# A change to a kernel

A Trainium2 kernel in raw Bass. Each change is traced through the code before it is run; then its result is given, and at the end why.

## The inputs

The reference program's inputs, by name, type and shape:

~~~text
L0_attn_hidden_states: float32 [8, 256, 256]
L0_attn_w_qkv: float32 [256, 768]
L0_attn_b_qkv: float32 [768]
L0_attn_w_proj: float32 [256, 256]
L0_attn_b_proj: float32 [256]
L0_ffn_router_w: float32 [256, 64]
L0_ffn_router_bias: float32 [64]
L0_ffn_wg: float32 [64, 256, 64]
L0_ffn_wu: float32 [64, 256, 64]
L0_ffn_wd: float32 [64, 64, 256]
L0_ffn_swg: float32 [2, 256, 256]
L0_ffn_swu: float32 [2, 256, 256]
L0_ffn_swd: float32 [2, 256, 256]
L1_attn_W_in: float32 [9248, 256]
L1_attn_conv_w: float32 [512, 1, 4]
L1_attn_conv_b: float32 [512]
L1_attn_A_log: float32 [32]
L1_attn_D_param: float32 [512]
L1_attn_dt_bias: float32 [32]
L1_attn_W_out: float32 [256, 512]
L1_ffn_W0: float32 [1024, 256]
L1_ffn_bias0: float32 [1024]
L1_ffn_W1: float32 [256, 1024]
L1_ffn_bias1: float32 [256]
~~~

## The kernel

This version passes the check below. Parts that the changes do not touch are left out, as marked.

~~~python
from contextlib import ExitStack
import concourse.bass as bass
from concourse import mybir
F32 = mybir.dt.float32
F32R = mybir.dt.float32r
BF16 = mybir.dt.bfloat16
F16 = mybir.dt.float16
ALU = mybir.AluOpType
ACT = mybir.ActivationFunctionType
AX = mybir.AxisListType
P = 128
D = 256
KD = D // P
B, S = 8, 256
NT = B * S // P
TOK = B * S
EPS = 1e-5
NH, HD = 16, 16
NE, FE, TOPK = 64, 64, 4
ROUTED = NE * FE // P
SHARED = 4
WBLK = 3 * D
BIG = 3.0e38
SH, SHD, SN = 32, 16, 128
DI = SH * SHD
NC = DI // P
CHUNK = 512
# ... lines 28 to 39 left out
        for sem in self.held[self.bank]:
# ... lines 41 to 46 left out
    def sem(self, name):
        self.count += 1
        held = self.held[self.bank]
        held.append(self.nc.alloc_semaphore(f"{name}_{self.count}", num=BANKS[self.bank][len(held)]))
        return held[-1]
# ... lines 52 to 55 left out
        def sb(name, shape, dt=F32):
            self.count += 1
            return ctx.enter_context(self.nc.sbuf_tensor(f"{name}_{self.count}", shape, dt))
# ... lines 59 to 83 left out
STACK = SHIFT + PARTS
# ... lines 85 to 87 left out
def stage_front(chip, x, xh, xl, ident, blank, vpad, qk_dram, stack, consts, ins):
    nc = chip.nc
    chip.next_stage()
    NB = 2 * KD
    STEPS = NCH * NB
    PARTBUFS = 3
    with ExitStack() as ctx:
        sb, pb = chip.memory(ctx)
# ... lines 96 to 98 left out
        negmean, var, rstd, shift = (sb(n, [P, NT]) for n in ("negmean", "var", "rstd", "shift"))
# ... lines 100 to 112 left out
        x_in = [chip.sem("x_in") for _ in range(NCH)]
        chain, pool_link = chip.sem("norm_chain"), chip.sem("pool_link")
        var_ready, rstd_ready = chip.sem("var_ready"), chip.sem("rstd_ready")
        ident_in = chip.sem("ident_in")
        xn_ready, xn_turned = chip.sem("xn_ready"), chip.sem("xn_turned")
        hi_ready, lo_ready = chip.sem("hi_ready"), chip.sem("lo_ready")
        loaded, raw_loaded, split_done = chip.sem("loaded"), chip.sem("raw_loaded"), chip.sem("split_done")
        bias_ready = chip.sem("bias_ready")
        qk_done, qk_whole, qk_rest = chip.sem("qk_done"), chip.sem("qk_whole"), chip.sem("qk_rest")
        qk_mid, qk_parts = chip.sem("qk_mid"), chip.sem("qk_parts")
        qk_stored = [chip.sem("qk_stored") for _ in range(PARTBUFS)]
        v_done, v_out, gaps_set = chip.sem("v_done"), chip.sem("v_out"), chip.sem("gaps_set")
        def tiles(g):
            return slice(g * FRONT, (g + 1) * FRONT)
        def split_order(n):
            return (0, 1, 2) if n % NB < KD else (2, 1, 0)
        def stored_until(n):
            return (n // PARTBUFS + 1) * len(RUNS) * 16
        with nc.Block() as block:
            @block.sync
            def _(sp):
                sp.dma_start(x[:, tiles(0), :], ins["x"][:, tiles(0), :]).then_inc(x_in[0], 16)
                sp.dma_start(ident[:], ins["ident"]).then_inc(ident_in, 16)
                sp.dma_start(wraw[:], ins["wqkv"]).then_inc(raw_loaded, 16)
                sp.dma_start(bqk[:], ins["bqk"]).then_inc(loaded, 16)
                sp.dma_start(bv[:], ins["bv"]).then_inc(loaded, 16)
# ... lines 139 to 145 stand in the diff
                    sp.wait_ge(qk_parts, n + 1)
                    side, k = blk // KD, blk % KD
                    for run in RUNS:
                        r, z, at = run[side]
                        sp.dma_start(qk_dram[side, k, r:z, :, c * CHUNK:(c + 1) * CHUNK]
                                     .rearrange("r p t -> p r t"),
                                     parts[:, n % PARTBUFS, at:at + z - r, :]).then_inc(qk_stored[n % PARTBUFS], 16)
                    if n == NB + 1:
                        for m in range(NB - PARTBUFS, NB):
                            sp.wait_ge(qk_stored[m % PARTBUFS], stored_until(m))
                        for u in range(FIRST_UNITS):
                            load_stack(sp, qk_dram, stack, consts["in_loaded"], u)
                for m in range(STEPS - PARTBUFS, STEPS):
                    sp.wait_ge(qk_stored[m % PARTBUFS], stored_until(m))
            @block.gpsimd
            def _(pool):
                chip.clear_old()
                link = linker(pool, pool_link)
                def deviations(g):
                    pool.wait_ge(var_ready, g + 1)
                    link(nc.gpsimd.tensor_tensor(rstd[:, tiles(g)], var[:, tiles(g)], power[:, tiles(g)], ALU.pow))
                    nc.gpsimd.tensor_tensor(shift[:, tiles(g)], negmean[:, tiles(g)], rstd[:, tiles(g)],
                                            ALU.mult).then_inc(rstd_ready, 1)
                def gaps(c):
                    pairs = vpad[:, tiles(c), :].rearrange("p t (a z) -> p t a z", z=2 * VW)
                    nc.gpsimd.memset(pairs[:, :, :, HD:HD + VW], 0.0).then_inc(gaps_set, 1)
                def lowest(n):
                    _, mid, low = (parts[:, n % PARTBUFS, m, :] for m in split_order(n))
                    pool.wait_ge(qk_mid, n + 1)
                    nc.gpsimd.tensor_tensor(low, rest[:, n % 2, :], mid, ALU.subtract).then_inc(qk_parts, 1)
# ... lines 176 to 229 left out
            def _(act):
                def normal(g):
                    act.wait_ge(rstd_ready, g + 1)
                    for b in range(g * FSEQS, (g + 1) * FSEQS):
                        if b >= 2:
                            act.wait_ge(xn_turned, b - 1)
                        for i in range(2):
                            t = 2 * b + i
                            last = nc.scalar.activation(xn[:, b % 2, i, :], x[:, t, :], ACT.Identity,
                                                        bias=shift[:, t:t + 1], scale=rstd[:, t:t + 1])
                        last.then_inc(xn_ready, 1)
                def high_part(g):
                    for b in range(g * FSEQS, (g + 1) * FSEQS):
                        act.wait_ge(xn_turned, b + 1)
                        nc.scalar.activation(xh[:, :, b * S:(b + 1) * S], turned[b % 2][:],
                                             ACT.Copy).then_inc(hi_ready, 1)
                def take(n):
# ... lines 247 to 252 left out
                    form = dict(bias=bqk_s[:, blk:blk + 1], scale=1.0 / HD if blk < KD else 1.0)
                    nc.scalar.activation(whole[:, n % 2, :], pq[n % 3][:], ACT.Identity, **form)
                    nc.scalar.activation(parts[:, n % PARTBUFS, split_order(n)[0], :], pq[n % 3][:], ACT.Identity,
                                         **form).then_inc(qk_whole, 1)
# ... lines 257 to 267 left out
            def _(dve):
# ... lines 269 to 319 left out
                dve.wait_ge(loaded, 32)
# ... lines 321 to 327 left out
                        if blk == 2 and c + 1 < NCH:
                            low_parts(c + 1)
                        keep(n)
                        if blk == 0 and c + 2 < NCH:
                            statistics(c + 2)
HALF = NH // 2
UNITS = 2 * B
QUADS = 4
HEADS = [2 * g + odd for odd in range(2) for g in range(QUADS)]
ROOM = 6
LEAD = 2
FIRST_UNITS = 4
HELD = 8
S_BANKS, T_BANKS = 2, 3
LAG_PV, AT_TURN, AT_NORM, AT_PROJ, AT_ADD = 2, 0, 3, 5, 6
def load_stack(sp, qk_dram, stack, in_loaded, u):
    seq, k = u // 2, u % 2
    for side in range(2):
        src = qk_dram[side, k, :, :, seq * S:(seq + 1) * S]
        sp.dma_start(stack[0:ALIBI, u % ROOM, side, :, :],
                     src.rearrange("r (c j) l -> (r c) j l", c=HD)).then_inc(in_loaded[u % ROOM], 16)
FILL_FIRST, FILL_AT = 7, 4
def stage_attention(chip, vpad, qk_dram, stack, consts, y, ident, fill, ins):
    nc = chip.nc
    chip.next_stage()
    STEPS = UNITS * HALF
# ... lines 354 to 363 stand in the diff
        probT = sb("probT", [P, HELD, 3 * P])
        rinv = sb("rinv", [P, S])
        oT = sb("oT", [P, 2, KD, S])
        ps = [pb(f"ps{n}", [P, 512]) for n in range(S_BANKS)]
        pst = [pb(f"pst{n}", [P, 512]) for n in range(T_BANKS)]
        po = [pb(f"po{n}", [P, 2, S]) for n in range(2)]
        misc = pb("misc", [P, 512])
        ones_set = chip.sem("ones_set")
# ... lines 372 to 378 stand in the diff
        projected, y_ready = chip.sem("projected"), chip.sem("y_ready")
        def head(n):
            return n // HALF, HEADS[n % HALF]
        with nc.Block() as block:
            @block.sync
            def _(sp):
                def load(u):
                    if u >= ROOM:
                        sp.wait_ge(turned, (u - ROOM + 1) * HALF)
                    load_stack(sp, qk_dram, stack, in_loaded, u)
                def place(u):
                    sp.wait_ge(max_split, u + 1)
                    for part in range(PARTS):
                        row = stack[SHIFT + part:SHIFT + part + 1, u % ROOM, 0, :, :]
                        sp.dma_start(row.rearrange("p j (t l) -> p (j t) l", l=P),
                                     short[:, part, :]).then_inc(shift_loaded[u % 2], 16)
                for u in range(LEAD):
                    place(u)
                for u in range(UNITS):
                    if u + FIRST_UNITS < UNITS:
                        load(u + FIRST_UNITS)
                    if FILL_AT <= u < FILL_AT + FILL_FIRST:
                        fill(sp, u - FILL_AT)
                    if u + LEAD < UNITS:
                        place(u + LEAD)
            @block.gpsimd
            def _(pool):
                chip.clear_old()
                nc.gpsimd.memset(ones[:], 0.0).then_inc(ones_set, 1)
                pool.wait_ge(ones_set, 1)
                for odd in range(2):
                    last = nc.gpsimd.memset(ones[:, odd, odd * HD:(odd + 1) * HD], 1.0)
                last.then_inc(ones_set, 1)
                link = linker(pool, split_link)
                for u in range(UNITS):
                    pool.wait_ge(shift_out, u + 1)
                    if u:
                        pool.wait_ge(shift_loaded[(u - 1) % 2], ((u - 1) // 2 + 1) * PARTS * 16)
                    link(nc.gpsimd.tensor_copy(short[:, 0, :], shift[:]))
                    link(nc.gpsimd.tensor_tensor(left[:], shift[:], short[:, 0, :], ALU.subtract))
                    link(nc.gpsimd.tensor_copy(short[:, 1, :], left[:]))
                    nc.gpsimd.tensor_tensor(short[:, 2, :], left[:], short[:, 1, :], ALU.subtract
# ... lines 421 to 427 stand in the diff
                    if n % HALF == 0:
                        pe.wait_ge(in_loaded[u % ROOM], (u // ROOM + 1) * LOADS * 16)
                    if n >= S_BANKS:
# ... lines 431 to 440 stand in the diff
                    if n % HALF == 0:
                        pe.wait_ge(shift_loaded[u % 2], (u // 2 + 1) * PARTS * 16)
                    if n >= T_BANKS:
                        pe.wait_ge(exped, n - T_BANKS + 1)
# ... lines 445 to 455 stand in the diff
                    seq, k = u // 2, u % 2
                    pe.wait_ge(exped, n + 1)
                    if not odd and u >= 2:
                        pe.wait_ge(normed, u - 1)
                    for m, (lo, col) in enumerate(((0, 0), (P, S))):
                        for side in range(2):
                            for g in range(QUADS):
                                h = k * HALF + 2 * g + odd
                                left_side = (vpad[:, 2 * seq + m, h * VW:(h + 1) * VW], ones[:, odd, :])[side]
                                last = nc.tensor.matmul(
                                    po[u % 2][g * VW:(g + 1) * VW, side, lo:S], left_side,
                                    probT[:, (n - QUADS + 1 + g) % HELD, col:col + S - lo],
                                    start=(not odd and m == 0 and side == 0), stop=(odd == 1 and m == 1),
# ... lines 469 to 481 stand in the diff
                    pe.wait_ge(shift_out, min(2 * seq + 4, UNITS))
                    for t in range(2):
                        for k in range(KD):
                            last = nc.tensor.matmul(misc[:, t * D:(t + 1) * D], oT[:, seq % 2, k, t * P:(t + 1) * P],
                                                    wproj[:, k, :], start=(k == 0), stop=(k == KD - 1),
                                                    skip_group_check=True)
                    last.then_inc(projected, 1)
                for i in range(-LEAD * HALF, STEPS + HALF):
                    n = i + LEAD * HALF
                    if n < STEPS:
                        scores(n)
                    if 0 <= i < STEPS:
                        scores_turned(i)
                    if n % HALF == AT_TURN and 0 < n <= STEPS:
                        turn(n // HALF - 1)
                    if i - LAG_PV >= 0 and (i - LAG_PV) % QUADS == QUADS - 1 and i - LAG_PV < STEPS:
                        values(i - LAG_PV)
                    if i % HALF == AT_PROJ and i >= 2 * HALF and i // HALF % 2 == 0:
                        project(i // HALF // 2 - 1)
            @block.scalar
            def _(act):
                def hand_over(u):
# ... lines 504 to 510 stand in the diff
                        act.wait_ge(pv_done, n // QUADS - 1)
                    nc.scalar.activation(probT[:, n % HELD, :], pst[n % T_BANKS][:, 0:3 * P], ACT.Exp
                                         ).then_inc(exped, 1)
                for i in range(-LEAD * HALF, STEPS):
                    n = i + LEAD * HALF
                    if i >= 0:
                        weigh(i)
                    if n % HALF == AT_TURN and 0 < n <= STEPS:
                        hand_over(n // HALF - 1)
            @block.vector
            def _(dve):
                def maxima(n):
# ... lines 523 to 539 stand in the diff
                        if u:
                            dve.wait_ge(normed, u)
                    cols = slice(half * P, (half + 1) * P)
                    nc.vector.reciprocal(rinv[:, cols], po[u % 2][:, 1, cols]).then_inc(inverted, 1)
                def normalise(u):
                    dve.wait_ge(inverted, 2 * u + 2)
                    nc.vector.tensor_tensor(oT[:, u // 2 % 2, u % 2, :], po[u % 2][:, 0, :], rinv[:],
                                            ALU.mult).then_inc(normed, 1)
                def add(seq):
                    dve.wait_ge(projected, seq + 1)
# ... lines 550 to 562 stand in the diff
                        normalise(i // HALF - 1)
                    if i % HALF == AT_ADD and i >= 2 * HALF and i // HALF % 2 == 0:
                        add(i // HALF // 2 - 1)
OVER = NE
SLOT_TILES = NE + OVER
SLOT_ROWS = SLOT_TILES * P
BLANK = 8
BLANKS = SLOT_TILES // BLANK
QUAD = 4
NQ = SLOT_TILES // QUAD
COPIES = 3 * QUAD
DEEP = 3
WEXP = D + P
U32 = mybir.dt.uint32
I32 = mybir.dt.int32
def stage_moe(chip, x, y, ident, xs, xs_clear, fill, ys, t, ins):
    with ExitStack() as room:
        sb, _ = chip.memory(room)
        xh, xl = (sb(name, [P, KD, TOK], F32R) for name in ("xh", "xl"))
        rows = sb("rows", [P, NT, D])
        stage_route(chip, x, rows, xh, xl, y, ident, xs, xs_clear, fill, t, ins)
    with ExitStack() as room:
        sb, _ = chip.memory(room)
        weights = sb("weights", [P, NE, WEXP])
        stage_slots(chip, ident, xs, ys, weights, t, ins)
def stage_route(chip, x, rows, xh, xl, y, ident, xs, xs_clear, fill, t, ins):
    nc = chip.nc
    chip.next_stage()
    TB = 8
    WBLK = 3 * D
    STEPS = SHARED * NCH
    slots, share, owner = t["slots"], t["share"], t["owner"]
    with ExitStack() as ctx:
        sb, pb = chip.memory(ctx)
# ... lines 597 to 622 left out
        negmean, var, rstd, shift = (sb(n, [P, 2, NT]) for n in ("negmean", "var", "rstd", "shift"))
        before = sb("before", [P, NE])
# ... lines 625 to 634 left out
        ps = [pb(f"ranks{n}", [P, TB, NE]) for n in range(2)]
# ... lines 636 to 641 left out
        loaded, chain, pool_link = chip.sem("loaded"), chip.sem("router_chain"), chip.sem("pool_link")
# ... lines 643 to 658 left out
        with nc.Block() as block:
            @block.sync
            def _(sp):
                for dst, src in ((wraw, "router_w"), (bias, "router_b"), (sums, "sums"), (places, "places")):
                    sp.dma_start(dst[:], ins[src]).then_inc(loaded, 16)
# ... lines 664 to 668 left out
            def _(pool):
# ... lines 670 to 674 left out
                def deviations(kind, g):
                    pool.wait_ge(var_ready, kind * NCH + g + 1)
                    link(nc.gpsimd.tensor_tensor(rstd[:, kind, tiles(g)], var[:, kind, tiles(g)], power[:], ALU.pow))
                    nc.gpsimd.tensor_tensor(shift[:, kind, tiles(g)], negmean[:, kind, tiles(g)],
# ... lines 679 to 702 left out
            def _(pe):
# ... lines 704 to 725 left out
                def count(g):
                    for j in range(g * TPC, (g + 1) * TPC):
                        last = nc.tensor.matmul(pn[:, 0:NE], sums[:, 1, :], chosen[:, j, :], start=(j == 0),
                                                stop=(j == NT - 1), skip_group_check=True)
                    if g == NCH - 1:
                        last.then_inc(counted, 1)
                def rank(g):
                    n = g * TPC // TB
                    at = g * TPC % TB
                    last = nc.tensor.matmul(ps[n][:, at:at + TPC, :], sums[:, 0, :], chosen[:, tiles(g), :],
                                            start=(g == 0), stop=False, skip_group_check=True)
                    for j in range(g * TPC, (g + 1) * TPC):
                        for n in range(2):
                            to = max(j + 1 - n * TB, 0)
                            if to < TB:
                                last = nc.tensor.matmul(ps[n][:, to:, :], sums[:, 1, :],
                                                        chosen[:, j:j + 1, :].broadcast_to([P, TB - to, NE]),
                                                        start=(j == 0 and n == 1), stop=(j == (n + 1) * TB - 2),
                                                        skip_group_check=True)
# ... lines 745 to 765 left out
                def down(c, s):
# ... lines 767 to 769 left out
                    for i in range(TPC):
                        for m, (a, w) in enumerate(((hh, sh), (hh, sl), (hl, sh))):
                            last = nc.tensor.matmul(acc[i // 2][:, i % 2, :], a[:, s % 2, i * P:(i + 1) * P],
                                                    w[:, s, 2 * D:3 * D], start=(s == 0 and m == 0 and i % 2 == 0),
                                                    stop=(s == SHARED - 1 and m == 2), skip_group_check=True)
# ... lines 775 to 790 left out
                nc.tensor.matmul(pn[0:1, 2 * P:3 * P], own[:, 0:1], ident[:], start=True, stop=True,
                                 skip_group_check=True).then_inc(owner_turned, 1)
                down(NCH - 1, SHARED - 1)
            @block.scalar
            def _(act):
                def scaled(dst, src, kind, i):
                    return nc.scalar.activation(dst, src, ACT.Identity, bias=shift[:, kind, i:i + 1],
                                                scale=rstd[:, kind, i:i + 1])
                def high_part(b):
                    act.wait_ge(xn_turned, b + 1)
                    nc.scalar.activation(xh[:, :, b * S:(b + 1) * S], turned[b % len(turned)],
                                         ACT.Copy).then_inc(hi_ready, 1)
# ... lines 803 to 815 left out
                def take(c):
                    act.wait_ge(down_done, (c + 1) * SHARED)
                    for n in range(2):
                        last = nc.scalar.activation(y[:, c * TPC + 2 * n:c * TPC + 2 * n + 2, :], acc[n][:], ACT.Copy)
                    last.then_inc(y_out, 1)
                for n in range(STEPS):
# ... lines 822 to 828 left out
                    nc.scalar.activation(hh[:, n % 2, :], prod[:, n % 2, :], ACT.Copy).then_inc(hi_done, 1)
# ... lines 830 to 836 left out
            def _(dve):
                link = linker(dve, chain)
                def statistics(src, kind, g):
                    for i in range(g * TPC, (g + 1) * TPC):
                        last = nc.vector.bn_stats(stats[:, kind, i, :], src[:, i, :])
# ... lines 842 to 863 left out
                def choose(g):
# ... lines 865 to 871 left out
                    for i in range(g * TPC, (g + 1) * TPC):
                        last = nc.vector.match_replace(left[:, i, :], best[:, i, :], ranked[:, i, :], -BIG)
# ... lines 874 to 889 left out
                def find_slots(g):
                    n = g * TPC // TB
                    at = g * TPC % TB
                    ranks, part = ps[n][:, at:at + TPC, :], tiles(g)
# ... lines 894 to 917 left out
                def find_owners():
                    link(nc.vector.tensor_scalar(before[:], until, places[:, 2 * NE:], None, ALU.is_le))
                    link(nc.vector.tensor_reduce(own[:, 1:2], before[:], AX.X, ALU.add))
# ... lines 921 to 936 left out
                dve.wait_ge(loaded, 64)
# ... lines 938 to 941 left out
                nc.vector.memset(ranked[:, :, NE:], BIG)
# ... lines 943 to 964 left out
                link(nc.vector.tensor_reduce(top[:], logit[:], AX.X, ALU.max))
# ... lines 966 to 970 left out
                link(nc.vector.tensor_reduce(total[:], expd[:], AX.X, ALU.add))
                link(nc.vector.reciprocal(inv[:], total[:]))
                link(nc.vector.tensor_tensor(expd[:], expd[:], inv[:].unsqueeze(2).broadcast_to([P, NT, NE]), ALU.mult))
                for n in range(3, STEPS):
                    step(n)
                    k = n - 3
                    if k < TOPK:
# ... lines 978 to 980 left out
                        link(nc.vector.tensor_reduce(share[:, :, k], moved[:], AX.X, ALU.add))
                dve.wait_ge(owner_turned, 1)
                nc.vector.tensor_copy(owner[:], pn[0:1, 2 * P:3 * P]).then_inc(owner_out, 1)
def stage_slots(chip, ident, xs, ys, weights, t, ins):
# ... lines 985 to 987 left out
    with ExitStack() as ctx:
        sb, pb = chip.memory(ctx)
# ... lines 990 to 997 left out
        py = [[pb(f"py{n}{k}", [P, QUAD, P]) for k in range(KD)] for n in range(2)]
# ... lines 999 to 1008 left out
        with nc.Block() as block:
# ... lines 1010 to 1097 left out
            def _(act):
                def copy(g):
# ... lines 1100 to 1102 left out
                    nc.scalar.activation(xT[:, g % 2, 0:2, :], pt[0][:], ACT.Copy).then_inc(copied[0], 1)
                copy(0)
                for g in range(NQ + 1):
# ... lines 1106 to 1112 left out
                    if g >= 1:
# ... lines 1114 to 1116 left out
                        nc.scalar.activation(yg[:, (g - 1) % 2, :, 0:P], py[(g - 1) % 2][0][:],
                                             ACT.Copy).then_inc(y_out[0], 1)
# ... lines 1119 to 1142 left out
TAPS = 4
# ... lines 1144 to 1148 left out
MID_KINDS = 2
OF_Y, OF_X = range(MID_KINDS)
def stage_mid(chip, x, y, xh, xl, ys, moe, t, ident, ins):
# ... lines 1152 to 1155 left out
    with ExitStack() as ctx:
        sb, pb = chip.memory(ctx)
# ... lines 1158 to 1161 left out
        negmean, var, rstd, shift = (sb(n, [P, MID_KINDS, NT]) for n in ("negmean", "var", "rstd", "shift"))
# ... lines 1163 to 1190 left out
        loaded, raw_loaded, split_done = chip.sem("loaded"), chip.sem("raw_loaded"), chip.sem("split_done")
# ... lines 1192 to 1209 left out
        with nc.Block() as block:
            @block.sync
            def _(sp):
                sp.dma_start(wraw[:], ins["w_in"]).then_inc(raw_loaded, 16)
                for dst, src in ((tri, "tri"), (chan, "chan"), (dt_bias, "dt_bias"), (rate, "rate_log")):
                    sp.dma_start(dst[:], ins[src]).then_inc(loaded, 16)
# ... lines 1216 to 1234 left out
            def _(pool):
# ... lines 1236 to 1245 left out
                def deviations(kind, g):
                    pool.wait_ge(var_ready, MID_KINDS * g + kind + 1)
                    link(nc.gpsimd.tensor_tensor(rstd[:, kind, tiles(g)], var[:, kind, tiles(g)], power[:], ALU.pow))
                    nc.gpsimd.tensor_tensor(shift[:, kind, tiles(g)], negmean[:, kind, tiles(g)],
# ... lines 1250 to 1338 left out
            def _(act):
                def scaled(dst, src, kind, i):
                    return nc.scalar.activation(dst, src, ACT.Identity, bias=shift[:, kind, i:i + 1],
                                                scale=rstd[:, kind, i:i + 1])
# ... lines 1343 to 1352 left out
                def high_part(g):
                    for b in range(2 * g, 2 * g + 2):
                        act.wait_ge(xn_turned, b + 1)
                        nc.scalar.activation(xh[:, :, b * S:(b + 1) * S], turned[b % 2][:],
                                             ACT.Copy).then_inc(hi_ready, 1)
                def take(c, some):
                    for n in some:
                        blk = order(c)[n]
                        act.wait_ge(proj_done, c * CB_IN + n + 1)
                        src = pin[n % 3]
                        halves = src[:].rearrange("p (b s) -> p b s", s=S)
                        if blk < NC:
                            if c:
                                act.wait_ge(silu_done, (c - 1) * NC + blk + 1)
                            nc.scalar.activation(pad[:, blk, :, TAPS - 1:], halves, ACT.Copy)
                            last = nc.scalar.activation(conv[:, blk, :, :], halves, ACT.Identity,
                                                        bias=chan[:, blk, TAPS:TAPS + 1],
                                                        scale=chan[:, blk, TAPS - 1:TAPS])
                        elif blk < 2 * NC:
# ... lines 1372 to 1375 left out
                            last = nc.scalar.activation(gate[:, v % 2, :], src[:], ACT.Silu)
                        else:
                            last = nc.scalar.activation(z[:, c * CHUNK:(c + 1) * CHUNK], src[0:SH, :], ACT.Identity,
# ... lines 1379 to 1388 left out
                def values(c, v):
                    act.wait_ge(val_turned, c * NC + v + 1)
                    nc.scalar.activation(val[:, v, c * TPC:(c + 1) * TPC, :],
                                         pv[v % 2][:].rearrange("p (t n) -> p t n", n=P), ACT.Copy).then_inc(val_out, 1)
                act.wait_ge(loaded, CONSTS * 16)
# ... lines 1394 to 1416 left out
                link(nc.scalar.activation(flat(soft[:]), flat(soft[:]), ACT.Exp, scale=-1.0))
# ... lines 1418 to 1429 left out
            def _(dve):
# ... lines 1431 to 1443 left out
                def statistics(src, kind, g):
                    for i in range(g * TPC, (g + 1) * TPC):
                        last = nc.vector.bn_stats(stats[:, kind, i, :], src[:, i, :])
# ... lines 1447 to 1468 left out
                def convolve(c, first):
                    n = c * CONVS + first * (TAPS - 1)
                    dve.wait_ge(taken, taken_by(c, first + 1))
                    for k in range(TAPS - 2, -1, -1):
                        for v in (first, first + 1):
                            if k < TAPS - 2:
                                dve.wait_ge(conv_link, n - 1)
                            dst = conv[:, v, :, :]
                            nc.vector.scalar_tensor_tensor(dst, pad[:, v, :, k:k + S], chan[:, v, k:k + 1], dst,
# ... lines 1478 to 1484 left out
                dve.wait_ge(loaded, CONSTS * 16)
# ... lines 1486 to 1514 left out
        sb, _ = chip.memory(outer)
# ... lines 1516 to 1533 left out
KEEP = GROUPS + 2
# ... lines 1535 to 1537 left out
def stage_ssm_heads(chip, x, xh, xl, y, t, ins):
# ... lines 1539 to 1545 left out
    with ExitStack() as ctx:
        sb, pb = chip.memory(ctx)
# ... lines 1548 to 1550 left out
        mask = sb("mask", [P, P])
# ... lines 1552 to 1555 left out
        masked = sb("masked", [P, 2, CHUNK])
# ... lines 1557 to 1568 left out
        py = [pb(f"py{n}", [P, CHUNK]) for n in range(2)]
        pstate = pb("pstate", [P, B * SHD])
        psum = pcb + py
        loaded = chip.sem("loaded")
# ... lines 1573 to 1595 left out
        with nc.Block() as block:
            @block.sync
            def _(sp):
# ... lines 1599 to 1614 left out
                sp.dma_start(mask[:], ins["mask_turned"][:, 0:P]).then_inc(loaded, 16)
                sp.dma_start(skip[:], ins["skip"]).then_inc(loaded, 16)
# ... lines 1617 to 1676 left out
            def _(pe):
# ... lines 1678 to 1715 left out
                def outputs(n):
# ... lines 1717 to 1725 left out
                    for i in range(TPC):
                        for g in range(GROUPS):
                            last = nc.tensor.matmul(
# ... lines 1729 to 1731 left out
                                start=(not odd and i == 0), stop=(odd == 1), skip_group_check=True)
                    for q in range(BPC):
                        at = (c * BPC + q) * 2 * SHD
                        for g in range(GROUPS):
                            head = b * PER + ORDER[odd * GROUPS + g]
                            last = nc.tensor.matmul(
                                bank[g * 32:(g + 1) * 32, q * S + P:(q + 1) * S],
                                sums(head)[:, at:at + 2 * SHD], cS[:, (n - GROUPS + 1 + g) % KEEP, q, :],
                                start=False, stop=(odd == 1), skip_group_check=True)
# ... lines 1741 to 1762 left out
            def _(act):
                nc.scalar.activation(flat(rest[:]), flat(rest[:]), ACT.Exp).then_inc(rest_out, 1)
                def decays(n):
# ... lines 1766 to 1771 left out
                    for i in range(TPC):
                        o = slice(i * P, (i + 1) * P)
                        last = nc.scalar.activation(decay[:, n % 2, o], masked[:, n % 2, o], ACT.Exp,
# ... lines 1775 to 1779 left out
                for q in range(B):
# ... lines 1781 to 1783 left out
                    src = psum[n % len(psum)][:].rearrange("p (h d) -> p h d", d=SHD)
                    nc.scalar.activation(early[:, :, at], src[:, 0:EARLY, :], ACT.Copy)
                    nc.scalar.activation(late[:, :, at], src[:, EARLY:SH, :], ACT.Copy).then_inc(sums_out[0], 1)
                for n in range(HEAD_STEPS):
# ... lines 1788 to 1791 left out
                    nc.scalar.activation(bT[:, n % 2, :], pbT[:], ACT.Copy).then_inc(b_out, 1)
            @block.vector
            def _(dve):
                def decayed_values(q):
                    if q >= KEEP:
                        dve.wait_ge(summed, (q - KEEP + 1) * KD)
                    dst = mixT[:, q % KEEP, :].rearrange("p (v h d) -> p v h d", v=NC, d=SHD)
                    src = val[:, :, 2 * q, :].rearrange("p v (h d) -> p v h d", d=SHD)
                    by = rest[:, q, :].rearrange("p (v h) -> p v h", v=NC)
                    nc.vector.tensor_tensor(dst, src, by.unsqueeze(3).broadcast_to([P, NC, PER, SHD]),
                                            ALU.mult).then_inc(decayed, 1)
                def keep_sums(q):
# ... lines 1804 to 1806 left out
                    src = psum[n % len(psum)][:].rearrange("p (h d) -> p h d", d=SHD)
                    nc.vector.tensor_copy(early[:, :, at], src[:, 0:EARLY, :])
                    nc.vector.tensor_copy(late[:, :, at], src[:, EARLY:SH, :]).then_inc(sums_out[1], 1)
# ... lines 1810 to 1818 left out
                def mask_row(n):
# ... lines 1820 to 1822 left out
                    nc.vector.tensor_tensor(masked[:, n % 2, :].rearrange("p (i l) -> p i l", l=P),
                                            cumrow[:, n % CUMS, :].rearrange("p (i l) -> p i l", l=P),
                                            mask[:].unsqueeze(1).broadcast_to([P, TPC, P]), ALU.add
# ... lines 1826 to 1858 left out
                dve.wait_ge(loaded, 32)
# ... lines 1860 to 1877 left out
BACK_KINDS = 3
LN_Y, LN_X, LN_END = range(BACK_KINDS)
def stage_back(chip, t, x, y, xh, ident, ins):
# ... lines 1881 to 1886 left out
    with ExitStack() as ctx:
        sb, pb = chip.memory(ctx)
# ... lines 1889 to 1900 left out
        negmean, var, rstd, shift = (sb(n, [P, BACK_KINDS, NT]) for n in ("negmean", "var", "rstd", "shift"))
# ... lines 1902 to 1907 left out
        out_loaded, loaded = chip.sem("out_loaded"), chip.sem("loaded")
# ... lines 1909 to 1927 left out
        with nc.Block() as block:
            @block.sync
            def _(sp):
# ... lines 1931 to 1934 left out
                sp.dma_start(bias0[:], ins["ffn_b0"]).then_inc(loaded, 16)
                sp.dma_start(bias1[:], ins["ffn_b1"]).then_inc(loaded, 16)
# ... lines 1937 to 1941 left out
            def _(pool):
# ... lines 1943 to 1945 left out
                for kind, g in order:
                    pool.wait_ge(var_ready, until(kind, g))
                    link(nc.gpsimd.tensor_tensor(rstd[:, kind, tiles(g)], var[:, kind, tiles(g)], power[:], ALU.pow))
                    nc.gpsimd.tensor_tensor(shift[:, kind, tiles(g)], negmean[:, kind, tiles(g)],
                                            rstd[:, kind, tiles(g)], ALU.mult).then_inc(rstd_ready, 1)
            @block.tensor
            def _(pe):
# ... lines 1953 to 1984 left out
                def down(g, n):
# ... lines 1986 to 1989 left out
                    for i in range(TPC):
                        for j, w in enumerate((wh, wl)):
                            last = nc.tensor.matmul(acc[i // 2][:, i % 2, :], hid[:, m % DEEP_HID, i * P:(i + 1) * P],
                                                    w[:, n, D:2 * D], start=(n == 0 and j == 0 and i % 2 == 0),
                                                    stop=(n == NFH - 1 and j == 1), skip_group_check=True)
# ... lines 1995 to 2008 left out
            def _(act):
                def take(b):
                    act.wait_ge(projected, b + 1)
                    nc.scalar.activation(y[:, 2 * b:2 * b + 2, :], po[b % 2][:], ACT.Copy).then_inc(y_in, 1)
                def scaled(dst, src, kind, i):
                    return nc.scalar.activation(dst, src, ACT.Identity, bias=shift[:, kind, i:i + 1],
                                                scale=rstd[:, kind, i:i + 1])
# ... lines 2016 to 2020 left out
                def normal(b):
# ... lines 2022 to 2027 left out
                    nc.scalar.activation(xn[:, b % 2, :, :], xn16[:, b % 2, :, :], ACT.Copy).then_inc(xn_ready, 1)
                def high_part(b):
                    act.wait_ge(xn_turned, b + 1)
                    nc.scalar.activation(xh[:, :, b * S:(b + 1) * S], turned[b % 2][:], ACT.Copy).then_inc(hi_ready, 1)
# ... lines 2032 to 2038 left out
                for n in range(NFH):
                    act.wait_ge(raw_loaded[n // (NFH // 2)], 16)
                    nc.scalar.activation(wh[:, n, :], wraw[:, n, :], ACT.Copy).then_inc(w_high, 1)
# ... lines 2042 to 2053 left out
                act.wait_ge(loaded, 32)
# ... lines 2055 to 2069 left out
            def _(dve):
                link = linker(dve, chain)
                def statistics(src, kind, g):
                    for i in range(g * TPC, (g + 1) * TPC):
                        last = nc.vector.bn_stats(stats[:, kind, i, :], src[:, i, :])
# ... lines 2075 to 2115 left out
                dve.wait_ge(loaded, 32)
# ... lines 2117 to 2131 left out
                add(NCH - 1, end_scaled).then_inc(x_final, 1)
def program(nc, io):
    with ExitStack() as mem:
        chip = Chip(nc)
        x = mem.enter_context(nc.sbuf_tensor("x", [P, NT, D], F32))
        y = mem.enter_context(nc.sbuf_tensor("y", [P, NT, D], F32))
        ident = mem.enter_context(nc.sbuf_tensor("ident", [P, P], F32))
        xs = nc.dram_tensor("slots_in", (SLOT_ROWS, D), F32).ap()
        ys = nc.dram_tensor("slots_out", (SLOT_ROWS, D), F32).ap()
        xs_clear = chip.kept_sem("xs_clear")
        sb, _ = chip.memory(mem)
        moe = {
            "slots": sb("slots", [P, NT, TOPK], U32),
            "share": sb("share", [P, NT, TOPK]),
            "owner": sb("owner", [1, P], I32),
        }
        front = mem.enter_context(ExitStack())
        blank = front.enter_context(nc.sbuf_tensor("blank", [P, BLANK, D], F32))
        def fill(sp, part):
            rows = xs.rearrange("(a p n) d -> a p (n d)", p=P, n=BLANK)
            sp.dma_start(rows[part, :, :], flat(blank[:])).then_inc(xs_clear, 16)
        with ExitStack() as att:
            sb, _ = chip.memory(att)
            vpad = sb("vpad", [P, NT, NH * VW])
            stack = sb("stack", [STACK, ROOM, 2, HALF, S], BF16)
            consts = {
# ... lines 2158 to 2164 stand in the diff
            qk_dram = nc.dram_tensor("qk_parts", (2, KD, len(PAIRS), P, TOK), BF16).ap()
            with ExitStack() as first:
                sb, _ = chip.memory(first)
                xh, xl = (sb(name, [P, KD, TOK], F32R) for name in ("xh", "xl"))
                stage_front(chip, x, xh, xl, ident, blank, vpad, qk_dram, stack, consts, io)
            stage_attention(chip, vpad, qk_dram, stack, consts, y, ident, fill, io)
        stage_moe(chip, x, y, ident, xs, xs_clear, (range(FILL_FIRST, BLANKS), fill), ys, moe, io)
        front.close()
        sb, _ = chip.memory(mem)
        xh, xl = (sb(name, [P, KD, TOK], F32R) for name in ("xh", "xl"))
        stage_ssm(chip, x, xh, xl, y, ys, moe, ident, io)
def slopes(n):
    start = 2.0 ** (-8.0 / n)
    return [start ** (i + 1) for i in range(n)]
def layouts(a):
    import numpy as np
    def bcast(v):
        return np.broadcast_to(v.reshape(1, -1), (P, v.size)).copy()
    out = {}
    out["x"] = a["L0_attn_hidden_states"].reshape(NT, P, D).transpose(1, 0, 2)
    w, bias = a["L0_attn_w_qkv"], a["L0_attn_b_qkv"]
    cols = np.arange(2 * D).reshape(2 * KD, P // HD, HD).transpose(0, 2, 1).reshape(-1)
    cols = np.concatenate([cols, np.arange(2 * D, 3 * D)])
    out["wqkv"] = w[:, cols].reshape(KD, P, 3 * D).transpose(1, 0, 2)
    out["bqk"] = bias[cols[:2 * D]].reshape(2 * KD, P).T
    out["bv"] = bcast(bias[2 * D:])
    out["wproj"] = a["L0_attn_w_proj"].reshape(KD, P, D).transpose(1, 0, 2)
    out["bproj"] = bcast(a["L0_attn_b_proj"])
    alibi = np.zeros((2 * PARTS, 2, NH, S), np.dtype("bfloat16"))
    alibi[PARTS:, 1] = 1.0
    left = np.array(slopes(NH), np.float32)
    for part in range(PARTS):
        alibi[part, 0] = left.astype(alibi.dtype)[:, None]
        left = left - left.astype(alibi.dtype).astype(np.float32)
        alibi[part, 1] = np.arange(S)
    halves = alibi.reshape(2 * PARTS, 2, 2, HALF, S).transpose(0, 2, 1, 3, 4)
    out["alibi"] = np.concatenate([halves] * (ROOM // 2), axis=1)
# ... lines 2202 to 2208 stand in the diff
    for shared in ("swg", "swu"):
        sh = a["L0_ffn_" + shared].reshape(2, KD, P, SHARED // 2, P).transpose(2, 0, 3, 1, 4)
        cols.append(sh.reshape(P, SHARED, D))
    cols.append(a["L0_ffn_swd"].reshape(SHARED, P, D).transpose(1, 0, 2))
    out["shared_w"] = np.concatenate(cols, axis=2)
    up = np.stack([a["L0_ffn_wg"].reshape(NE, KD, P, FE), a["L0_ffn_wu"].reshape(NE, KD, P, FE)], axis=3)
    down = a["L0_ffn_wd"].reshape(NE, FE, KD, P).transpose(0, 2, 1, 3)
    out["expert_w"] = np.concatenate([up.transpose(0, 2, 1, 3, 4).reshape(NE, P, D), down.reshape(NE, P, P)], axis=2)
    out["expert_quads"] = out["expert_w"].reshape(NE // QUAD, QUAD, P, WEXP).transpose(0, 2, 1, 3)
    sums = np.ones((P, 2, P), np.float32)
    sums[:, 0] = ~low & ~np.eye(P, dtype=bool)
    out["sums"] = sums.astype(np.dtype("bfloat16"))
    first = np.arange(NE, dtype=np.float32) * P
    out["places"] = np.concatenate([bcast(first), bcast(NE * P - P - first), np.arange(P, dtype=np.float32)[:, None]],
                                   axis=1)
    w_in = a["L1_attn_W_in"].T
    nbc = SH * SN
    edge = np.zeros((D, CB_IN * P), np.float32)
    edge[:, :2 * DI] = w_in[:, :2 * DI]
    edge[:, 2 * DI:2 * DI + SH] = w_in[:, 2 * DI + 2 * nbc:]
    out["w_in"] = edge.reshape(KD, P, CB_IN * P).transpose(1, 0, 2)
    bc = w_in[:, 2 * DI:2 * DI + 2 * nbc].reshape(KD, P, 2, SH, SN)
    out["w_bc"] = bc.transpose(3, 1, 2, 0, 4).reshape(SH, P, 2 * KD * P)
    chan = np.concatenate([a["L1_attn_conv_w"].reshape(DI, TAPS), a["L1_attn_conv_b"].reshape(DI, 1)], axis=1)
    out["chan"] = chan.reshape(NC, P, TAPS + 1).transpose(1, 0, 2)
    out["dt_bias"] = a["L1_attn_dt_bias"].reshape(SH, 1)
    out["rate_log"] = bcast(a["L1_attn_A_log"])
    out["tri"] = np.stack([low.T, low & ~np.eye(P, dtype=bool)], axis=1).astype(np.float32)
    masked = np.where(low.T, 0.0, -BIG)
    out["mask_turned"] = np.concatenate([masked, np.zeros((P, P))], axis=1).astype(np.float32)
    out["skip"] = a["L1_attn_D_param"].reshape(NC, P).T
    out["w_out"] = a["L1_attn_W_out"].T.reshape(NC, P, D).transpose(1, 0, 2)
    w0 = a["L1_ffn_W0"].T.reshape(KD, P, NFH, P).transpose(1, 2, 0, 3).reshape(P, NFH, D)
    w1 = a["L1_ffn_W1"].T.reshape(NFH, P, D).transpose(1, 0, 2)
    out["ffn_w"] = np.concatenate([w0, w1], axis=2)
    out["ffn_b0"] = a["L1_ffn_bias0"].reshape(NFH, P).T
    out["ffn_b1"] = bcast(a["L1_ffn_bias1"])
    return {k: np.ascontiguousarray(v) for k, v in out.items()}
def kernel(**inputs):
    import concourse.bacc as bacc
    import numpy as np
    from concourse.bass_utils import run_bass_kernel_spmd
    arrays = layouts({k: np.asarray(v) for k, v in inputs.items()})
    nc = bacc.Bacc("TRN2", target_bir_lowering=False, num_devices=1)
    io = {}
    for name, v in arrays.items():
        io[name] = nc.dram_tensor(f"in_{name}", v.shape, mybir.dt.from_np(v.dtype), kind="ExternalInput").ap()
    io["out"] = nc.dram_tensor("result", (P, NT, D), mybir.dt.from_np(np.dtype("float32")),
# ... lines 2257 to 2259 left out
    got = np.asarray(r.results[0]["result"])
    return got.reshape(P, NT, D).transpose(1, 0, 2).reshape(B, S, D)
~~~

## The check

Each version is built for the chip and then run in the instruction-level simulator with its race detector on. The run must end, and the outputs must be finite and agree with the reference within bounds. A version can fail by a data race, a semaphore race, a deadlock, NaN or inf, wrong values, a read of memory that it has not written, or a refusal by the build. The simulator fills memory that was never written with NaN and refuses most reads of bytes that still belong to an earlier tile.

## Change 1, to the kernel above

~~~diff
--- before.py
+++ after.py
@@ -139,7 +139,7 @@
                 for g in range(1, NCH):
                     sp.dma_start(x[:, tiles(g), :], ins["x"][:, tiles(g), :]).then_inc(x_in[g], 16)
                 sp.dma_start(stack[ALIBI:, :, :, :, :], ins["alibi"]).then_inc(consts["loaded"], 16)
-                for name in ("identb", "causal_add", "bproj", "wproj"):
+                for name in ("identb", "causal_add", "reach", "bproj", "wproj"):
                     sp.dma_start(consts[name][:], ins[name]).then_inc(consts["loaded"], 16)
                 for n in range(STEPS):
                     c, blk = n // NB, n % NB
@@ -354,10 +354,10 @@
     LOADS = 2
     with ExitStack() as ctx:
         sb, pb = chip.memory(ctx)
-        wproj, bproj, identb, mask = (consts[n] for n in ("wproj", "bproj", "identb", "causal_add"))
+        wproj, bproj, identb, mask, reach = (consts[n] for n in ("wproj", "bproj", "identb", "causal_add", "reach"))
         ones = sb("ones", [P, 2, VW])
-        third = sb("third", [P, 2, HALF, 3])
-        negmax = sb("negmax", [P, 2, HALF, 2])
+        masked = sb("masked", [P, 2, 3 * P])
+        highest = sb("highest", [P, 2, HALF, 2])
         shift = sb("shift", [2 * HALF, P])
         short = sb("short", [2 * HALF, PARTS, P], BF16)
         left = sb("left", [2 * HALF, P])
@@ -372,7 +372,7 @@
         loaded, in_loaded = consts["loaded"], consts["in_loaded"]
         shift_loaded = [chip.sem("shift_loaded") for _ in range(2)]
         scored, maxed = chip.sem("scored"), chip.sem("maxed")
-        joined, max_turned, shift_out = chip.sem("joined"), chip.sem("max_turned"), chip.sem("shift_out")
+        max_turned, shift_out = chip.sem("max_turned"), chip.sem("shift_out")
         split_link, max_split = chip.sem("split_link"), chip.sem("max_split")
         turned, exped, pv_done = chip.sem("turned"), chip.sem("exped"), chip.sem("pv_done")
         inverted, normed = chip.sem("inverted"), chip.sem("normed")
@@ -421,7 +421,7 @@
                                             ).then_inc(max_split, 1)
             @block.tensor
             def _(pe):
-                pe.wait_ge(loaded, 5 * 16)
+                pe.wait_ge(loaded, 6 * 16)
                 pe.wait_ge(ones_set, 2)
                 def scores(n):
                     u, h = head(n)
@@ -431,10 +431,8 @@
                         pe.wait_ge(maxed, n - S_BANKS + 1)
                     q, k = (stack[0:SHIFT, u % ROOM, side, h, :] for side in range(2))
                     dst = ps[n % S_BANKS]
-                    nc.tensor.matmul(dst[:, 0:P], q[:, 0:P], k[:, 0:P], start=True, stop=False)
-                    nc.tensor.matmul(dst[:, 0:P], identb[:], mask[:, 0, :], start=False, stop=True)
-                    nc.tensor.matmul(dst[:, P:3 * P], q[:, P:S], k, start=True, stop=False, skip_group_check=True)
-                    nc.tensor.matmul(dst[:, 2 * P:3 * P], identb[:], mask[:, 0, :], start=False, stop=True,
+                    nc.tensor.matmul(dst[:, 0:P], q[:, 0:P], k[:, 0:P], start=True, stop=True)
+                    nc.tensor.matmul(dst[:, P:3 * P], q[:, P:S], k, start=True, stop=True,
                                      skip_group_check=True).then_inc(scored, 1)
                 def scores_turned(n):
                     u, h = head(n)
@@ -445,11 +443,11 @@
                     q, k = (stack[:, u % ROOM, side, h, :] for side in range(2))
                     dst = pst[n % T_BANKS]
                     nc.tensor.matmul(dst[:, 0:S], k[:, 0:P], q, start=True, stop=False, skip_group_check=True)
-                    nc.tensor.matmul(dst[:, 0:P], identb[:], mask[:, 1, :], start=False, stop=True,
+                    nc.tensor.matmul(dst[:, 0:P], identb[:], mask[:], start=False, stop=True,
                                      skip_group_check=True)
                     nc.tensor.matmul(dst[:, S:3 * P], k[:, P:S], q[:, P:S], start=True, stop=False,
                                      skip_group_check=True)
-                    nc.tensor.matmul(dst[:, S:3 * P], identb[:], mask[:, 1, :], start=False, stop=True,
+                    nc.tensor.matmul(dst[:, S:3 * P], identb[:], mask[:], start=False, stop=True,
                                      skip_group_check=True).then_inc(turned, 1)
                 def values(n):
                     u, odd = n // HALF, n % HALF // QUADS
@@ -469,13 +467,13 @@
                                     skip_group_check=True)
                     last.then_inc(pv_done, 1)
                 def turn(u):
-                    pe.wait_ge(joined, u + 1)
+                    pe.wait_ge(maxed, (u + 1) * HALF)
                     if u:
                         pe.wait_ge(shift_out, u)
                     seq = (u - 4) // 2
                     if seq >= 0:
                         pe.wait_ge(y_ready, seq + 1)
-                    nc.tensor.transpose(misc[0:2 * HALF, 0:P], negmax[:, u % 2, :, :].rearrange("p j t -> p (j t)"),
+                    nc.tensor.transpose(misc[0:2 * HALF, 0:P], highest[:, u % 2, :, :].rearrange("p j t -> p (j t)"),
                                         ident[:]).then_inc(max_turned, 1)
                 def project(seq):
                     pe.wait_ge(normed, 2 * seq + 2)
@@ -504,7 +502,7 @@
                     act.wait_ge(max_turned, u + 1)
                     if u:
                         act.wait_ge(max_split, u)
-                    nc.scalar.activation(shift[:], misc[0:2 * HALF, 0:P], ACT.Copy).then_inc(shift_out, 1)
+                    nc.scalar.activation(shift[:], misc[0:2 * HALF, 0:P], ACT.Copy, scale=-1.0).then_inc(shift_out, 1)
                 def weigh(n):
                     act.wait_ge(turned, n + 1)
                     if n >= HELD:
@@ -523,17 +521,15 @@
                     u, j = n // HALF, HEADS[n % HALF]
                     dve.wait_ge(scored, n + 1)
                     if n % HALF == 0 and u >= 2:
-                        dve.wait_ge(joined, u - 1)
-                    src = ps[n % S_BANKS][:, 0:3 * P].rearrange("p (m l) -> p m l", l=P)
-                    nc.vector.tensor_reduce(third[:, u % 2, j, :], src, AX.X, ALU.max, negate=True).then_inc(maxed, 1)
-                def join(u):
-                    dve.wait_ge(maxed, (u + 1) * HALF)
-                    if u >= 2:
                         dve.wait_ge(max_turned, u - 1)
-                    m = third[:, u % 2, :, :]
-                    nc.vector.tensor_copy(negmax[:, u % 2, :, 0], m[:, :, 0])
-                    nc.vector.tensor_tensor(negmax[:, u % 2, :, 1], m[:, :, 1], m[:, :, 2], ALU.min
-                                            ).then_inc(joined, 1)
+                    form = dict(scale=1.0, scalar=-BIG, op0=ALU.add, op1=ALU.max)
+                    src, dst = ps[n % S_BANKS], masked[:, n % 2, :]
+                    if n >= 2:
+                        dve.wait_ge(maxed, n - 1)
+                    nc.vector.tensor_tensor_reduce(dst[:, 0:P], src[:, 0:P], reach[:, P:2 * P],
+                                                   accum_out=highest[:, u % 2, j, 0:1], **form)
+                    nc.vector.tensor_tensor_reduce(dst[:, P:3 * P], src[:, P:3 * P], reach[:],
+                                                   accum_out=highest[:, u % 2, j, 1:2], **form).then_inc(maxed, 1)
                 def invert(u, half):
                     if half == 0:
                         dve.wait_ge(pv_done, 2 * u + 2)
@@ -550,13 +546,11 @@
                     nc.vector.tensor_tensor(y[:, 2 * seq:2 * seq + 2, :], misc[:].rearrange("p (t n) -> p t n", n=D),
                                             bproj[:].unsqueeze(1).broadcast_to([P, 2, D]), ALU.add
                                             ).then_inc(y_ready, 1)
-                dve.wait_ge(loaded, 5 * 16)
+                dve.wait_ge(loaded, 6 * 16)
                 for i in range(-LEAD * HALF, STEPS + HALF):
                     n = i + LEAD * HALF
                     if n < STEPS:
                         maxima(n)
-                    if n % HALF == HALF - 1 and n < STEPS:
-                        join(n // HALF)
                     if i % HALF in (AT_NORM, AT_NORM + 1) and i >= HALF:
                         invert(i // HALF - 1, i % HALF - AT_NORM)
                     if i % HALF == AT_NORM + 1 and i >= HALF:
@@ -2158,7 +2152,8 @@
                 "wproj": sb("wproj", [P, KD, D]),
                 "bproj": sb("bproj", [P, D]),
                 "identb": sb("identb", [P, P], BF16),
-                "causal_add": sb("mask", [P, 2, P], BF16),
+                "causal_add": sb("mask", [P, P], BF16),
+                "reach": sb("reach", [P, 2 * P]),
                 "in_loaded": [chip.kept_sem("in_loaded") for _ in range(ROOM)],
                 "loaded": chip.kept_sem("att_loaded"),
             }
@@ -2202,7 +2197,8 @@
     low = np.tril(np.ones((P, P), bool))
     out["ident"] = np.eye(P, dtype=np.float32)
     out["identb"] = np.eye(P).astype(np.dtype("bfloat16"))
-    out["causal_add"] = np.where(np.stack([low, low.T], axis=1), 0.0, -BIG).astype(np.dtype("bfloat16"))
+    out["causal_add"] = np.where(low.T, 0.0, -BIG).astype(np.dtype("bfloat16"))
+    out["reach"] = np.concatenate([np.zeros((P, P)), np.where(low, 0.0, -BIG)], axis=1).astype(np.float32)
     out["router_w"] = a["L0_ffn_router_w"].reshape(KD, P, NE).transpose(1, 0, 2)
     out["router_b"] = bcast(a["L0_ffn_router_bias"])
     cols = []
~~~

### Trace

1. The hunks in order.
 - Front `sp`: "reach" joins the constant DMAs on `consts["loaded"]`.
 - Attention setup: `masked` [P, 2, 3P] is new, `third` goes, and `negmax` becomes `highest` [P, 2, HALF, 2].
 - Semaphore `joined` goes.
 - PE wait: 5*16 becomes 6*16.
 - `scores`: the two mask matmuls go.
 - `scores_turned`: `mask[:, 1, :]` becomes `mask[:]`.
 - `turn`: waits on `maxed` instead of `joined` and reads `highest`.
 - `hand_over`: gains `scale=-1.0`.
 - `maxima`: two `tensor_tensor_reduce`; `join` and its call go.
 - DVE wait: 6*16.
 - Constants: mask is [P, P], `reach` is [P, 2P]; host arrays follow.

2. Does the `loaded` count match? The alibi DMA adds 16, and five names ("identb", "causal_add", "reach", "bproj", "wproj") add 80. The total is 96 = 6*16, reached only when all six have completed. The Trainium skill's DMA page says that only the full count means all data landed, and 96 is the full count. PE and DVE both wait for it before their loops, so `reach` and `mask` are written before their first read.

3. Shapes and names of the constants. `out["reach"]` concatenates [128,128] zeros with [128,128] of 0 or -BIG, giving [128,256] float32, the shape and dtype of `sb("reach", [P, 2 * P])`. `io` takes every key of `layouts`, so `ins["reach"]` exists. `out["causal_add"]` is `low.T`, [128,128] bfloat16, matching the new tile. -3.0e38 is finite in both dtypes.

4. Does the mask act on the right axes? In `scores`, q is stationary, so the output partition is the query and the column the key. `low[q, k]` is true for k <= q. Columns 0:P hold queries 0-127 against keys 0-127 and take `reach[:, P:2 * P]`, the causal half. Columns P:3P hold queries 128-255 against keys 0-255 and take the full `reach`: zero for keys 0-127, causal for 128-255. That is the causal maximum of both halves.
 In `scores_turned` the key is the partition, and `low.T` is true for k <= q. This was slice 1 of the old stack, so `mask[:]` carries the same numbers.

5. Do the shortened PSUM groups still hold? The first matmul writes 0:P of a bank with start and stop, the second P:3P likewise. The second start clears written-bits over the bank. The PSUM page states that bits, not data, are cleared, so columns 0:P stay readable, and no accumulating matmul follows them. `scored` is on the second; that page says matmuls complete in program order, so the first is covered. Columns 384-511 are not read.

6. Operands of the two reductions. `src` is PSUM, `reach` is SBUF, output and accumulator are SBUF float32: one PSUM tensor input, which VectorE permits. All start at partition 0. Shapes are [P,128] with [P,128] and [P,256] with [P,256]; `accum_out` is [P,1]. With add, scale 1.0, then max from -BIG, each sum is the score or about -3.0e38. A score would have to be near -4e37 for overflow. The diagonal is always allowed, so the maximum is a true score.

7. `masked` reuse. `masked[:, n % 2, :]` is written at n and was last written at n-2. For n=2 the wait is `maxed` >= 1, met by n=0; for n=9 it is 8, met by n=7; for n=127 it is 126, met by n=125. The two writes within one n are to disjoint columns. Nobody reads `masked`, so no reader can race with it.

8. `highest` reuse. At u=2, n=16, DVE waits `max_turned` >= 1, so the transpose of u=0, which read the same slot, has finished. At u=15 the wait is 14, given by turn(13). Only the first step of a unit waits, and later steps follow it on the same queue. Entries: `j` runs over the eight HEADS and both last indices are written, so `turn` reads 16 written columns.

9. Does `turn` see every maximum? `join` carried the waits `maxed` >= (u+1)*HALF and `max_turned`. The first is now in `turn` and the second in `maxima`. `maxed` rises once per n, on the second reduction. The first stands before it on VectorE, which the Trainium skill's PSUM page calls a strict FIFO. Might the first reduction's accumulator still be unwritten at that increment? The vector page describes the pipe emptying before the next op starts, though it says that a next op that is not held starts earlier, and it warns that this is no visibility fence for reads. For u=0 the second reduction of n=7 streams 256 elements after the first's 128, and the replaced `join` signalled two writes through one trailing increment in the same shape. The printed order gives PE no earlier release. The same increment frees the score bank for `scores(n + 2)`, after both PSUM reads.

10. Could the earlier `max_turned` wait deadlock? DVE at n=16 waits for turn(0), which PE issues at n=10, before scores(16). Since `maxima(16)` also needs `scored` 17, the new wait adds no dependency beyond PE's own order. For turn(4), PE stands at n=42 and needs `maxed` 40 and `y_ready` 1. add(0) runs on DVE at i=22, n=38, before DVE's n=48. At the end, turn(15) runs at n=130 with `maxed` 128, delivered at n=127. No cycle.

11. Sign. Before, `negate=True` gave negative maxima and `ALU.min` joined them. Now `highest` is positive, and `hand_over` copies with scale -1.0. The ScalarE page gives func(scale * in + bias), so `shift` is again minus the maximum, in the same (j t) order. The three-way split then receives the same values.

12. Space. The attention stage gains 3072 (`masked`) - 192 (`third`) + 1024 (`reach`) - 256 (`mask`) = 3648 bytes per partition; the front gains 768. The printed front tiles leave some room, but part of its list is left out, so that total cannot be formed. One semaphore fewer is held.

13. Weighing. The riskiest new access is PE's read of `highest` after the removed join; `pe.wait_ge(maxed, (u + 1) * HALF)` closes it, and `dve.wait_ge(max_turned, u - 1)` closes the reverse direction. The remaining doubts are the unprinted front allocation and the builder's treatment of the fused reduction. No printed line leads to a failure, so a pass is forecast.

Verdict before the run: it passes the check (chance of passing: 83 in 100).

### Result

The version passed the check. It also gave the right result on a Trainium2 chip.

## Why change 1 passed

A near version failed with a data race:

~~~text
RaceCondition: Single-core race (core 0)
WRITE(masked_66) without proper synchronization with prior op WRITE(masked_66) which is DVE instruction #121, but this WRITE is only synchronized with DVE instructions through #120.
[cut]
~~~

From that version to this one:

~~~diff
--- before.py
+++ after.py
@@ -357,5 +357,5 @@
         wproj, bproj, identb, mask, reach = (consts[n] for n in ("wproj", "bproj", "identb", "causal_add", "reach"))
         ones = sb("ones", [P, 2, VW])
-        masked = sb("masked", [P, 2 * P])
+        masked = sb("masked", [P, 2, 3 * P])
         highest = sb("highest", [P, 2, HALF, 2])
         shift = sb("shift", [2 * HALF, P])
@@ -524,8 +524,10 @@
                         dve.wait_ge(max_turned, u - 1)
                     form = dict(scale=1.0, scalar=-BIG, op0=ALU.add, op1=ALU.max)
-                    src = ps[n % S_BANKS]
-                    nc.vector.tensor_tensor_reduce(masked[:, 0:P], src[:, 0:P], reach[:, P:2 * P],
+                    src, dst = ps[n % S_BANKS], masked[:, n % 2, :]
+                    if n >= 2:
+                        dve.wait_ge(maxed, n - 1)
+                    nc.vector.tensor_tensor_reduce(dst[:, 0:P], src[:, 0:P], reach[:, P:2 * P],
                                                    accum_out=highest[:, u % 2, j, 0:1], **form)
-                    nc.vector.tensor_tensor_reduce(masked[:], src[:, P:3 * P], reach[:],
+                    nc.vector.tensor_tensor_reduce(dst[:, P:3 * P], src[:, P:3 * P], reach[:],
                                                    accum_out=highest[:, u % 2, j, 1:2], **form).then_inc(maxed, 1)
                 def invert(u, half):
~~~

The weak place is the scratch output `masked`, which nothing reads but every step writes. The near version had one buffer of [P, 2 * P], and both reductions of a step wrote columns 0:P of it with no wait between them. The message reports a write of `masked` that is "only synchronized with DVE instructions through #120" while the prior write is #121. So, by the message, two writes on the same VectorE queue need a wait even though they are issued in order; the vector page gives a like warning for a read-after-write on one engine, which its drain does not make safe. The message does not name the source lines of the pair; likely they are the two reductions of one step, or of adjoining steps.

The passing version removes both overlaps. `dst[:, 0:P]` and `dst[:, P:3 * P]` are disjoint, so the two writes of one step never meet. `masked[:, n % 2, :]` separates adjoining steps, and `dve.wait_ge(maxed, n - 1)` makes step n wait for the increment of step n-2, the last user of its half: at n=2 the value is 1, at n=127 it is 126.

The maxima are guarded elsewhere: `pe.wait_ge(maxed, (u + 1) * HALF)` before the transpose, and `dve.wait_ge(max_turned, u - 1)` before a slot of `highest` is rewritten.

The trace in hindsight. The forecast was right. Step 7 decided it: it found the disjoint columns within a step and the wait that covers the half used two steps earlier, and its values recount correctly (the waits at n=2, 9 and 127 are met by steps 0, 7 and 125). Step 9 and step 8 close the accesses to `highest`. Step 13 put the riskiest access at the transpose's read of `highest`; the near run shows the scratch writes were the place that actually broke. Step 10 has false numbers: it takes `AT_TURN` as 2, which is `LAG_PV`, while the printed tuple sets `AT_TURN` to 0, so turn(0), turn(4) and turn(15) run at n=8, 40 and 128, not 10, 42 and 130 (which `n <= STEPS` would exclude). Its conclusion still holds, because `maxed` 8, 40 and 128 are delivered at n=7, 39 and 127, and add(0) runs at n=38, before turn(4). The pass settles the open doubts in steps 9, 12 and 13: one trailing increment covers both reductions in this checker, the allocation fits, and the builder accepts the fused reduction with its accumulator. Step 12 rested partly on the left-out front tiles.

To carry over. When a VectorE instruction gains a scratch output that nobody reads, check its writes against each other: each rewrite of the same bytes needs a wait that covers the earlier write, or an explicit drain, or separate columns.
